# A bound on outstanding gathers in the GpSimd neighbour-row loop of the expert/attention stage

A Trainium2 kernel in raw Bass, reviewed for correctness before it was run.

## The reference

~~~python
import numpy as np
import jax
import jax.numpy as jnp
def _softmax(x, axis=-1):
    return jax.nn.softmax(x, axis=axis)
def _gelu(x):
    return jax.nn.gelu(x, approximate=True)
def _silu(x):
    return jax.nn.silu(x)
def _sigmoid(x):
    return jax.nn.sigmoid(x)
def _layernorm(x, axis=-1, eps=1e-05):
    m = jnp.mean(x, axis=axis, keepdims=True)
    v = jnp.var(x, axis=axis, keepdims=True)
    return (x - m) / jnp.sqrt(v + eps)
def _scatter_add(tgt, idx, src, axis=0):
    return tgt.at[idx].add(src)
def _segment_sum(src, seg, n):
    return jax.ops.segment_sum(src, seg, n)
kernel_name = 'mk_gps_d1_gnn_r8_88f187'
def setup_inputs(seed: int=0):
    np.random.seed(seed)
    _w = jnp.asarray
    def _rec_inputs():
        import jax
        import jax.numpy as jnp
        _gk = jax.random.key(seed)
        x = -0.0006008 + 1.001 * jax.random.normal(jax.random.fold_in(_gk, 1), (12500, 256), jnp.float32)
        _s = jax.random.randint(jax.random.fold_in(_gk, 2), (100000,), 0, 12500, jnp.int32)
        _d = jax.random.randint(jax.random.fold_in(_gk, 3), (100000,), 0, 12500, jnp.int32)
        _loop = jnp.arange(12500, dtype=jnp.int32)
        src = jnp.concatenate([_s, _d, _loop])
        dst = jnp.concatenate([_d, _s, _loop])
        _o = jnp.argsort(dst, stable=True)
        src = src[_o]
        dst = dst[_o]
        return (x, src, dst)
    x, src, dst = _rec_inputs()
    def _L0_gnn_setup():
        import jax, jax.numpy as jnp
        import numpy as np
        N_NODES = 1250
        N_EDGES = 40000
        D_IN = 256
        D_OUT = 256
        key = jax.random.key(seed)
        k1, k2, k3, k4 = jax.random.split(key, 4)
        x = jax.random.normal(k1, (N_NODES, D_IN), dtype=jnp.float32)
        edge_index = jax.random.randint(k2, (2, N_EDGES), 0, N_NODES, dtype=jnp.int64)
        weight = jax.random.normal(k3, (2 * D_IN, D_OUT), dtype=jnp.float32) / np.sqrt(2 * D_IN)
        bias = jax.random.normal(k4, (D_OUT,), dtype=jnp.float32)
        return {'x': x, 'edge_index': edge_index, 'weight': weight, 'bias': bias}
    _L0_gnn_all = _L0_gnn_setup()
    _L0_gnn_in = {k: v for k, v in _L0_gnn_all.items() if k in ('weight', 'bias')}
    del _L0_gnn_all
    def _L0_mix_setup():
        import jax, jax.numpy as jnp
        import numpy as np
        HEADS = 8
        DIM_HEAD = 64
        EPS = 1e-05
        def _inst_norm_lastdim(t):
            mu = jnp.mean(t, axis=-1, keepdims=True)
            var = jnp.mean(jnp.square(t - mu), axis=-1, keepdims=True)
            return (t - mu) * jax.lax.rsqrt(var + EPS)
        key = jax.random.key(seed)
        k1, k2, k3, k4 = jax.random.split(key, 4)
        b, n, dim = (4, 1024, 256)
        inner = HEADS * DIM_HEAD
        x = jax.random.normal(k1, (b, n, dim), dtype=jnp.float32)
        Wqkv = jax.random.normal(k2, (3 * inner, dim), dtype=jnp.float32) * (1.0 / np.sqrt(dim))
        Wout = jax.random.normal(k3, (dim, inner), dtype=jnp.float32) * (1.0 / np.sqrt(inner))
        bout = jax.random.normal(k4, (dim,), dtype=jnp.float32) * 0.01
        return {'x': x, 'Wqkv': Wqkv, 'Wout': Wout, 'bout': bout}
    _L0_mix_all = _L0_mix_setup()
    _L0_mix_in = {k: v for k, v in _L0_mix_all.items() if k in ('Wqkv', 'Wout', 'bout')}
    del _L0_mix_all
    def _L0_ffn_setup():
        import jax, jax.numpy as jnp
        import numpy as np
        B, N, D = (16, 512, 256)
        NUM_EXPERTS, TOP_K, HEADS = (4, 2, 4)
        N_EDGES = 131072
        LN_EPS = 1e-05
        def _layernorm(x, g, b):
            mu = x.mean(-1, keepdims=True)
            var = ((x - mu) ** 2).mean(-1, keepdims=True)
            return (x - mu) * jax.lax.rsqrt(var + LN_EPS) * g + b
        def _forward(x, edge_index, W_gat, att_src, att_dst, b_gat, ln_gamma, ln_beta, W1, b1, W2, b2):
            Bc, Nc, Dc = x.shape
            M = Bc * Nc
            x_flat = x.reshape(M, Dc)
            h = (x_flat @ W_gat).reshape(M, HEADS, NUM_EXPERTS)
            loops = jnp.arange(M, dtype=edge_index.dtype)
            src = jnp.concatenate([edge_index[0], loops])
            dst = jnp.concatenate([edge_index[1], loops])
            a_src = (h * att_src).sum(-1)
            a_dst = (h * att_dst).sum(-1)
            e = jax.nn.leaky_relu(a_src[src] + a_dst[dst], negative_slope=0.2)
            e_max = jax.ops.segment_max(e, dst, num_segments=M)
            ee = jnp.exp(e - e_max[dst])
            denom = jax.ops.segment_sum(ee, dst, num_segments=M)
            alpha = ee / (denom[dst] + 1e-16)
            msg = h[src] * alpha[:, :, None]
            agg = jax.ops.segment_sum(msg, dst, num_segments=M).reshape(M, HEADS * NUM_EXPERTS) + b_gat
            scores = _layernorm(agg, ln_gamma, ln_beta).reshape(M, HEADS, NUM_EXPERTS).mean(1)
            scores = scores.reshape(Bc, Nc, NUM_EXPERTS)
            topk_s, topk_i = jax.lax.top_k(scores, TOP_K)
            w = jax.nn.softmax(topk_s, axis=-1)
            out = jnp.zeros_like(x)
            for ei in range(NUM_EXPERTS):
                g = jnp.where(topk_i == ei, w, 0.0).sum(-1)
                hh = jax.nn.gelu(x @ W1[ei] + b1[ei], approximate=False)
                out = out + g[..., None] * (hh @ W2[ei] + b2[ei])
            return out
        key = jax.random.key(seed)
        ks = jax.random.split(key, 8)
        s = 0.05
        return {'x': jax.random.normal(ks[0], (B, N, D), jnp.float32), 'W_gat': jax.random.normal(ks[1], (D, HEADS * NUM_EXPERTS), jnp.float32) * s, 'att_src': jax.random.normal(ks[2], (HEADS, NUM_EXPERTS), jnp.float32) * s, 'att_dst': jax.random.normal(ks[3], (HEADS, NUM_EXPERTS), jnp.float32) * s, 'b_gat': jnp.zeros((HEADS * NUM_EXPERTS,), jnp.float32), 'ln_gamma': jnp.ones((HEADS * NUM_EXPERTS,), jnp.float32), 'ln_beta': jnp.zeros((HEADS * NUM_EXPERTS,), jnp.float32), 'W1': jax.random.normal(ks[4], (NUM_EXPERTS, D, 2 * D), jnp.float32) * s, 'b1': jnp.zeros((NUM_EXPERTS, 2 * D), jnp.float32), 'W2': jax.random.normal(ks[5], (NUM_EXPERTS, 2 * D, D), jnp.float32) * s, 'b2': jnp.zeros((NUM_EXPERTS, D), jnp.float32), 'edge_index': jax.random.randint(ks[6], (2, N_EDGES), 0, B * N, jnp.int32)}
    _L0_ffn_all = _L0_ffn_setup()
    _L0_ffn_in = {k: v for k, v in _L0_ffn_all.items() if k in ('W_gat', 'att_src', 'att_dst', 'b_gat', 'ln_gamma', 'ln_beta', 'W1', 'b1', 'W2', 'b2', 'edge_index')}
    del _L0_ffn_all
    return {'x': x, 'src': src, 'dst': dst, 'L0_gnn_weight': _L0_gnn_in['weight'], 'L0_gnn_bias': _L0_gnn_in['bias'], 'L0_mix_Wqkv': _L0_mix_in['Wqkv'], 'L0_mix_Wout': _L0_mix_in['Wout'], 'L0_mix_bout': _L0_mix_in['bout'], 'L0_ffn_W_gat': _L0_ffn_in['W_gat'], 'L0_ffn_att_src': _L0_ffn_in['att_src'], 'L0_ffn_att_dst': _L0_ffn_in['att_dst'], 'L0_ffn_b_gat': _L0_ffn_in['b_gat'], 'L0_ffn_ln_gamma': _L0_ffn_in['ln_gamma'], 'L0_ffn_ln_beta': _L0_ffn_in['ln_beta'], 'L0_ffn_W1': _L0_ffn_in['W1'], 'L0_ffn_b1': _L0_ffn_in['b1'], 'L0_ffn_W2': _L0_ffn_in['W2'], 'L0_ffn_b2': _L0_ffn_in['b2'], 'L0_ffn_edge_index': _L0_ffn_in['edge_index']}
def reference(x, src, dst, L0_gnn_weight, L0_gnn_bias, L0_mix_Wqkv, L0_mix_Wout, L0_mix_bout, L0_ffn_W_gat, L0_ffn_att_src, L0_ffn_att_dst, L0_ffn_b_gat, L0_ffn_ln_gamma, L0_ffn_ln_beta, L0_ffn_W1, L0_ffn_b1, L0_ffn_W2, L0_ffn_b2, L0_ffn_edge_index):
    import jax
    import jax.numpy as jnp
    def _L0_gnn_ref(x, edge_index, weight, bias):
        import jax, jax.numpy as jnp
        import numpy as np
        N_NODES = 1250
        N_EDGES = 40000
        D_IN = 256
        D_OUT = 256
        n = x.shape[0]
        src, dst = (edge_index[0], edge_index[1])
        summed = jax.ops.segment_sum(x[src], dst, num_segments=n)
        deg = jax.ops.segment_sum(jnp.ones_like(src, dtype=x.dtype), dst, num_segments=n)
        agg = summed / jnp.maximum(deg, 1.0)[:, None]
        out = jnp.concatenate([x, agg], axis=-1) @ weight
        out = out / jnp.linalg.norm(out, axis=-1, keepdims=True)
        return out + bias
    def _L0_mix_ref(x, Wqkv, Wout, bout):
        import jax, jax.numpy as jnp
        import numpy as np
        HEADS = 8
        DIM_HEAD = 64
        EPS = 1e-05
        def _inst_norm_lastdim(t):
            mu = jnp.mean(t, axis=-1, keepdims=True)
            var = jnp.mean(jnp.square(t - mu), axis=-1, keepdims=True)
            return (t - mu) * jax.lax.rsqrt(var + EPS)
        b, n, dim = x.shape
        qkv = jnp.einsum('bnc,fc->bnf', x, Wqkv)
        q, k, v = jnp.split(qkv, 3, axis=-1)
        def to_heads(t):
            return t.reshape(b, n, HEADS, DIM_HEAD).transpose(0, 2, 1, 3)
        q, k, v = (to_heads(q), to_heads(k), to_heads(v))
        k = _inst_norm_lastdim(k)
        v = _inst_norm_lastdim(v)
        dots = jnp.einsum('bhnd,bhne->bhde', k, v)
        out = jnp.einsum('bhnd,bhde->bhne', q, dots) / n
        out = out.transpose(0, 2, 1, 3).reshape(b, n, HEADS * DIM_HEAD)
        return jnp.einsum('bnf,cf->bnc', out, Wout) + bout
    def _L0_ffn_ref(x, W_gat, att_src, att_dst, b_gat, ln_gamma, ln_beta, W1, b1, W2, b2, edge_index):
        import jax, jax.numpy as jnp
        import numpy as np
        B, N, D = (16, 512, 256)
        NUM_EXPERTS, TOP_K, HEADS = (4, 2, 4)
        N_EDGES = 131072
        LN_EPS = 1e-05
        def _layernorm(x, g, b):
            mu = x.mean(-1, keepdims=True)
            var = ((x - mu) ** 2).mean(-1, keepdims=True)
            return (x - mu) * jax.lax.rsqrt(var + LN_EPS) * g + b
        def _forward(x, edge_index, W_gat, att_src, att_dst, b_gat, ln_gamma, ln_beta, W1, b1, W2, b2):
            Bc, Nc, Dc = x.shape
            M = Bc * Nc
            x_flat = x.reshape(M, Dc)
            h = (x_flat @ W_gat).reshape(M, HEADS, NUM_EXPERTS)
            loops = jnp.arange(M, dtype=edge_index.dtype)
            src = jnp.concatenate([edge_index[0], loops])
            dst = jnp.concatenate([edge_index[1], loops])
            a_src = (h * att_src).sum(-1)
            a_dst = (h * att_dst).sum(-1)
            e = jax.nn.leaky_relu(a_src[src] + a_dst[dst], negative_slope=0.2)
            e_max = jax.ops.segment_max(e, dst, num_segments=M)
            ee = jnp.exp(e - e_max[dst])
            denom = jax.ops.segment_sum(ee, dst, num_segments=M)
            alpha = ee / (denom[dst] + 1e-16)
            msg = h[src] * alpha[:, :, None]
            agg = jax.ops.segment_sum(msg, dst, num_segments=M).reshape(M, HEADS * NUM_EXPERTS) + b_gat
            scores = _layernorm(agg, ln_gamma, ln_beta).reshape(M, HEADS, NUM_EXPERTS).mean(1)
            scores = scores.reshape(Bc, Nc, NUM_EXPERTS)
            topk_s, topk_i = jax.lax.top_k(scores, TOP_K)
            w = jax.nn.softmax(topk_s, axis=-1)
            out = jnp.zeros_like(x)
            for ei in range(NUM_EXPERTS):
                g = jnp.where(topk_i == ei, w, 0.0).sum(-1)
                hh = jax.nn.gelu(x @ W1[ei] + b1[ei], approximate=False)
                out = out + g[..., None] * (hh @ W2[ei] + b2[ei])
            return out
        return _forward(x, edge_index, W_gat, att_src, att_dst, b_gat, ln_gamma, ln_beta, W1, b1, W2, b2)
    edge_index = jnp.stack([src, dst])
    xn = _layernorm(x, axis=-1)
    x = x + _L0_gnn_ref(xn, edge_index, L0_gnn_weight, L0_gnn_bias) + _L0_mix_ref(xn[None], L0_mix_Wqkv, L0_mix_Wout, L0_mix_bout)[0]
    x = x + _L0_ffn_ref(_layernorm(x, axis=-1)[None], L0_ffn_W_gat, L0_ffn_att_src, L0_ffn_att_dst, L0_ffn_b_gat, L0_ffn_ln_gamma, L0_ffn_ln_beta, L0_ffn_W1, L0_ffn_b1, L0_ffn_W2, L0_ffn_b2, L0_ffn_edge_index)[0]
    return x
_drawn_inputs = setup_inputs
def setup_inputs(seed=0):
    import zlib
    import numpy as np
    out = dict(_drawn_inputs(seed))
    spreads = {'L0_ffn_b_gat': (0.0, 0.1),
     'L0_ffn_ln_gamma': (1.0, 0.2),
     'L0_ffn_ln_beta': (0.0, 0.1),
     'L0_ffn_b1': (0.0, 0.1),
     'L0_ffn_b2': (0.0, 0.1)}
    factors = {'L0_mix_bout': 2.777, 'L0_ffn_att_src': 2.732, 'L0_ffn_att_dst': 5.257}
    for name, (base, spread) in spreads.items():
        noise = np.random.default_rng([zlib.crc32(name.encode()), seed]).standard_normal(out[name].shape)
        drawn = base * np.exp(spread * noise) if base else spread * noise
        out[name] = jnp.asarray(drawn.astype(out[name].dtype))
    for name, factor in factors.items():
        out[name] = (out[name] * factor).astype(out[name].dtype)
    return out
~~~

## The kernel before

This version passed the check below.

Parts that the change does not touch are left out, as marked.

~~~python
import concourse.bass as bass
from concourse import mybir
from contextlib import ExitStack
f32 = mybir.dt.float32
i32 = mybir.dt.int32
bf16 = mybir.dt.bfloat16
ALU = mybir.AluOpType
ACT = mybir.ActivationFunctionType
AX = mybir.AxisListType
N, D = 12500, 256
NP = 125
NT = N // NP
NG = NT // 4
P = 128
EG = 212500
EF = 131072
GC = 1664
GJ = GC // P
FC = EF // P
HEADS, DH = 8, 64
INNER = HEADS * DH
NE = 4
RH = 4
ROW = 28
REC = 24
FAR = 16000.0
NEG = -1.0e30
MAGIC = 12582912.0
EPS = 1e-5
GU = 16
HU = GU // 2
SPANS = GC // GU
QUAD = 4
ID_BITS = 14
ID_MASK = (1 << ID_BITS) - 1
KEY_ONE = 1 << 30
AD_ROWS = EF + N + (P - NP) * NT
RES_ROWS = EF + 1 + P
LEVELS = 17
LANE_LEVELS = 10
W = 64
NB = FC // W
NBUF = 3
YR = 8
AR = 4
FT = 20
FG = NT // FT
NS = 2 * SPANS
MIX_AT = NT + 3
HISTS = FC // 8
POST_AT = 2 * SPANS + 4 - NT
SPANS_AT = SPANS - NT // 2
PLACES_AT = HISTS + 4
LN_TILES = -(-N // P)
LB = 14
LN_FIRST, LN_STEP = 28, 12
LN_BATCHES = LN_TILES // LB
LN_LEFT = N - (LN_TILES - 1) * P
def walk(eng, last, stages):
    on = lambda s: tuple(begin <= s - lag < end for lag, begin, end, _ in stages)
    def half(s, i):
        for works, (lag, _, _, emit) in zip(on(s), stages):
            if works:
                k = s - lag
                emit(k + i * 4, k // 2 + i * 2, k % 2, k // 2 % 2)
    s = 0
    while s < last:
        n = s
        while n + 4 <= last and all(on(n + u) == on(s) for u in range(4)):
            n += 4
        if n - s >= 8:
            with eng.Fori(0, (n - s) // 4) as i:
                for u in range(4):
                    half(s + u, i)
            s = n
        else:
            for u in range(4):
                half(s + u, 0)
            s += 4
def wait_after(eng, sem, value):
    if not (isinstance(value, int) and value <= 0):
        eng.wait_ge(sem, value)
def repeat(eng, count, body):
    with eng.If(count > 0):
        with eng.Fori(0, count) as i:
            body(i)
def to_all(row):
    return row.broadcast_to([P, row.shape[1]])
def along(a, n):
    return a.rearrange("p (m o) -> p m o", o=1).broadcast_to([a.shape[0], a.shape[1], n])
def row_of(a, n):
    return a.rearrange("(o f) -> o f", o=1).broadcast_to([NP, n])
def swaps_before(level):
    if level <= LANE_LEVELS:
        return 0
    home = LANE_LEVELS * (LANE_LEVELS + 1) // 2
    return home + sum(2 + (m - LANE_LEVELS) + LANE_LEVELS for m in range(LANE_LEVELS + 1, level))
def unit_after(b):
    t = int((b + 1) * 5.65) + 3
    return t if t % 4 < 2 else t + 4 - t % 4
def build(nc, x, src, dst, gnn_w, gnn_b, wqkv, wkv_t, wout_t, bout, w_gat, att_src, att_dst,
          b_gat, ln_g, ln_b, w1, b1, w2, b2, fedge, out):
    ctx = ExitStack()
    with ctx:
        sb = lambda name, shape, dt=f32: ctx.enter_context(nc.sbuf_tensor(name, shape, dt))
        pb = lambda name, shape, dt=f32: ctx.enter_context(nc.psum_tensor(name, shape, dt))
        sem = lambda name: ctx.enter_context(nc.semaphore(name))
        dram = lambda name, shape, dt=f32: nc.dram_tensor(name, shape, dt, kind="Internal").ap()
        xn_rows = dram("xn_rows", [N, D])
        sum_rows = dram("sum_rows", [2 * N + P, D + 1])
        x1_rows = dram("x1_rows", [NT, P, D])
        route_rows = dram("route_rows", [N, ROW])
        ad_rows = dram("ad_rows", [AD_ROWS, RH])
        rec_rows = dram("rec_rows", [RES_ROWS, REC])
        y_rows = dram("y_rows", [NT, P, NE * D])
        xn_turned = dram("xn_turned", [NT, P, 2 * NP])
        x2_turned = dram("x2_turned", [NT, P, 2 * NP])
        chunk_lo = dram("chunk_lo", [GC, 1])
        chunk_hi = dram("chunk_hi", [GC, 1])
        wide = sb("wide", [P, P + 1])
        ident, from_left = wide[:, 1:P + 1], wide[:, 0:P]
        above = sb("above", [P, P])
        iota_j = sb("iota_j", [P, P])
        iota_p = sb("iota_p", [P, 1])
        ones = sb("ones", [P, 1])
        neg_first = sb("neg_first", [P, NT])
        zeros_b = sb("zeros_b", [P, 512], bf16)
        eps_c = sb("eps_c", [P, 1])
        arena = sb("arena", [P, 8192])
        hi_e, lo_e, key_a, key_b = (arena[:, k * FC:(k + 1) * FC] for k in range(4))
        wkv = arena[:, 4096:6144].rearrange("p (k f) -> p k f", k=2)
        wq = arena[:, 6144:7168].rearrange("p (k f) -> p k f", k=4)
        wo = arena[:, 7168:8192].rearrange("p (k f) -> p k f", k=4)
        w1_sb = arena[:, 0:4096].rearrange("p (k e f) -> p k e f", k=2, e=NE)
        w2_sb = arena[:, 4096:8192].rearrange("p (e k f) -> p e k f", e=NE, k=4)
        idx = sb("idx", [P, FC], i32)
        keep = sb("keep", [P, FC])
        gap = sb("gap", [P, FC])
        first_i = sb("first_i", [P, 1], i32)
        lane = sb("lane", [P, 8])
        start_i = sb("start_i", [P, NT], i32)
        end_i = sb("end_i", [P, NT], i32)
        small = sb("small", [P, 64])
        ad_all = sb("ad_all", [P, NT, RH])
        s_const = sem("s_const")
        s_w = sem("s_w")
        s_v = sem("s_v")
        s_gate = sem("s_gate")
        s_adz = sem("s_adz")
        s_w1 = sem("s_w1")
        s_ads = sem("s_ads")
        PS = [pb(f"PS{k}", [P, 512]) for k in range(8)]
        graph = ExitStack()
        gb = lambda name, shape, dt=f32: graph.enter_context(nc.sbuf_tensor(name, shape, dt))
        wg = gb("wg", [P, 4, D])
        mix = gb("mix", [P, 2, D])
        wr = gb("wr", [P, 2, 24])
        att = gb("att", [P, 2, 16])
        bias_x = gb("bias_x", [P, D])
        bout_b = gb("bout_b", [P, D])
        gsrc = gb("gsrc", [P, GC], i32)
        gdst = gb("gdst", [P, GC])
        neg_node, step = gb("neg_node", [P, SPANS]), gb("step", [P, SPANS])
        gplan = gb("gplan", [1, SPANS + 2], i32)
        oh_hi = gb("oh_hi", [P, 8, NT], bf16)
        oh_lo = gb("oh_lo", [P, 8, NP], bf16)
        setup = ExitStack()
        flat = setup.enter_context(nc.sbuf_tensor("flat", [P, 18176], f32))[:]
        at = [0]
        def take(cols, dt=f32):
            v = flat[:, at[0]:at[0] + cols]
            at[0] += cols
            assert at[0] <= 18176
            return v if dt == f32 else v.bitcast(dt)
        tiles = lambda v: v.rearrange("p (j e) -> p j e", e=P)
        gd_i, gs_i = tiles(take(GC, i32)), tiles(take(GC, i32))
        g_f, gs_f = tiles(take(GC)), tiles(take(GC))
        fd_i, fs_i = take(FC, i32), take(FC, i32)
        f_d = take(FC)
        ft = take(FC)
        lo_b, hi_b = flat[:, 0:GC], flat[:, GC:2 * GC]
        node_lo, node_hi, hold = take(SPANS), take(SPANS), take(4 * SPANS)
        turned = []
        for of, to, n in ((g_f, gdst, GJ), (gs_f, gsrc, GJ)):
            for k in range(0, n, 4):
                m = min(4, n - k)
                turned.append((of[:, k:k + m, :], to[:, k * P:(k + m) * P], m))
        s_fd = sem("s_fd")
        s_gd = sem("s_gd")
# ... lines 190 to 194 left out
        with nc.Block() as block:
            @block.sync
            def _(sp):
                FULL = EG // (P * P) * P * P
# ... lines 199 to 223 left out
            @block.gpsimd
            def _(pool):
                nc.gpsimd.memset(wide[:], 0.0)
                nc.gpsimd.memset(above[:], 1.0)
# ... lines 228 to 232 left out
                nc.gpsimd.memset(end_i[:], EF).then_inc(s_const, 1)
                pool.wait_ge(s_const, 1)
                nc.gpsimd.affine_select(out=wide[:], in_=wide[:], compare_op=ALU.not_equal, fill=1.0, base=1,
                                        pattern=[[-1, P + 1]], channel_multiplier=1)
# ... lines 237 to 329 left out
        with ExitStack() as stage, nc.Block() as block:
            one = lambda name, shape, dt=f32: stage.enter_context(nc.sbuf_tensor(name, shape, dt))
            ev = lambda name: stage.enter_context(nc.semaphore(name))
# ... lines 333 to 342 left out
            AGAIN = PS[2]
# ... lines 344 to 357 left out
            TR = PS[0:2]
# ... lines 359 to 374 left out
            @block.gpsimd
            def _(pool):
                nc.gpsimd.iota(lane_no[:], [[0, 1]], base=0, channel_multiplier=1).then_inc(s_z, 1)
                nc.gpsimd.memset(zero4[:], 0.0).then_inc(s_z, 1)
                nc.gpsimd.memset(x_all[:, LN_TILES - 1, :], 0.0).then_inc(s_z, 1)
                for b in range(LN_BATCHES):
                    pool.wait_ge(s_rs, b + 1)
                    for j in range(b * LB, (b + 1) * LB):
                        nc.gpsimd.tensor_scalar(x_all[:, j, :], x_all[:, j, :], nm[:, j:j + 1], rs[:, j:j + 1],
                                                ALU.add, ALU.mult).then_inc(s_xo, 1)
                def add_again(count):
                    pool.wait_ge(s_xs, (LN_BATCHES + 1) * 16)
                    with pool.Fori(0, count) as c:
                        pool.wait_ge(s_ai, c * 16 + 16)
                        pool.sem_inc(s_gate, 1)
                        pool.indirect_dma_start(out=again_row[:, 0:D], out_offset=None, in_=xn_rows,
                                                in_offset=bass.IndirectOffsetOnAxis(ap=again_i[:, 0:1], axis=0)).then_inc(s_ar, 16)
                if_any(pool, chunks_again(pool), add_again)
            @block.sync
            def _(sp):
# ... lines 395 to 565 left out
        with ExitStack() as stage, nc.Block() as block:
            one = lambda name, shape, dt=f32: stage.enter_context(nc.sbuf_tensor(name, shape, dt))
            two = lambda name, shape, dt=f32: [one(f"{name}{u}", shape, dt) for u in range(2)]
            ev = lambda name: stage.enter_context(nc.semaphore(name))
# ... lines 570 to 587 left out
            SUM, XT, CNT, DT, KP, VP = PS[0], PS[1], PS[2], PS[3], PS[4:6], PS[6:8]
            UP, MP = PS[4:6], PS[6]
# ... lines 590 to 688 left out
            @block.gpsimd
            def _(pool):
                nc.gpsimd.iota(spare[:], [[1, NP]], base=EF, channel_multiplier=NP, allow_small_or_imprecise_dtypes=True).then_inc(s_sp, 1)
                for s in range(NS):
                    g, h, w = s // 2, s % 2, s // 2 % 2
                    pool.wait_ge(s_used[h], g + 1)
                    for q in range(HU):
                        pool.indirect_dma_start(out=rows[w][h][:, q, 0:D], out_offset=None, in_=xn_rows,
                                                in_offset=bass.IndirectOffsetOnAxis(ap=gsrc[:, s * HU + q:s * HU + q + 1], axis=0)
                                                ).then_inc(s_rows[w][(h * HU + q) // QUAD], 16)
                for t in range(NT):
                    pool.wait_ge(s_hc, t + 2)
                    pool.indirect_dma_start(out=ad_rows, out_offset=bass.IndirectOffsetOnAxis(ap=start_i[:, t:t + 1], axis=0),
                                            in_=ad_all[:, t, :], in_offset=None).then_inc(s_ads, 16)
            @block.vector
            def _(dve):
# ... lines 705 to 798 left out
                def residual(j, _, u, w):
# ... lines 800 to 802 left out
                    G, MX = GM[u][0:NP, 0:D], GM[u][0:NP, D:2 * D]
# ... lines 804 to 877 left out
            def _(pe):
# ... lines 879 to 953 left out
                def linear(j, _, u, w):
                    G, MX = GM[u][0:NP, 0:D], GM[u][0:NP, D:2 * D]
# ... lines 956 to 965 left out
                def turn_x2(j, _, u, w):
                    pe.wait_ge(s_x2, j + 3)
                    pe.wait_ge(s_x2c, j + 1)
                    for k in range(2):
                        last = nc.tensor.transpose(X2[:, k * NP:(k + 1) * NP], x2[u][:, k * P:(k + 1) * P], ident[0:NP, 0:NP])
                    last.then_inc(s_x2p, 1)
                def router(j, _, u, w):
                    pe.wait_ge(s_x2c, j + 2)
                    pe.wait_ge(s_hc, j + 1)
                    for k in range(2):
                        last = mm(H[0:NP, 0:24], x2_t[u][:, k * NP:(k + 1) * NP], wr[:, k, :], start=k == 0, stop=k == 1)
                    last.then_inc(s_h, 1)
                walk(pe, POST_AT + NT + 7, [
                    (2, 0, NT, keys_values), (1, 0, NT, turn), (3, 0, NT, outer), (POST_AT + 2, 0, NT, linear),
                    (POST_AT + 1, 0, NT, turn_mean), (POST_AT + 4, 0, NT, turn_x2), (POST_AT + 5, 0, NT, router), (0, 0, HISTS, count_nodes),
                    (MIX_AT, 0, 1, mixed), (PLACES_AT, 0, 1, places), (0, 0, NS, sums)])
        graph.close()
        with ExitStack() as stage, nc.Block() as block:
            one = lambda name, shape, dt=f32: stage.enter_context(nc.sbuf_tensor(name, shape, dt))
            two = lambda name, shape, dt=f32: [one(f"{name}{u}", shape, dt) for u in range(2)]
            ev = lambda name: stage.enter_context(nc.semaphore(name))
            b1_sb, b2_b = one("b1_sb", [P, 16]), one("b2_b", [NP, NE * D])
            bg, lg, lb = one("bg", [NP, 16]), one("lg", [NP, 16]), one("lb", [NP, 16])
            first_e = one("first_e", [NP, 4, 4])
            x2g = two("x2g", [P, 2, 4, NP])
            hid = one("hid", [P, 16, 4 * NP])
            y_sb = two("y_sb", [P, NE * D])
            nb = [one(f"nb{q}", [P, W, ROW]) for q in range(NBUF)]
            ad = one("ad", [P, FC, RH])
            ad_first = one("ad_first", [P, ROW])
            m_run = two("m_run", [P, RH, W + 1])
            z3, dd = one("z3", [P, 3, RH, W]), one("dd", [P, 2, RH, W])
            msg = one("msg", [P, W, 20])
            rec = two("rec", [P, W, REC])
            ends, endt = one("ends", [P, 4, 20]), one("endt", [20, 4, P])
            fm, fx = one("fm", [20, P + 1]), one("fx", [20, P + 1])
            zc, dc = one("zc", [20, 3, P]), one("dc", [20, 2, P])
            back = one("back", [P, 2, 20])
            fix_i, put_i, fix = one("fix_i", [P, 1], i32), one("put_i", [P, 1], i32), one("fix", [P, REC])
            z4, d4 = one("z4", [P, 3, RH]), one("d4", [P, 2, RH])
            own, res = two("own", [NP, FT, ROW]), two("res", [P, FT, REC])
            zf, df = one("zf", [NP, 3, FT, RH]), one("df", [NP, 2, FT, RH])
            q5, q6 = one("q5", [NP, FT, 20]), one("q6", [NP, FT, 20])
            rden, agg, asq = one("rden", [NP, FT, 4]), one("agg", [NP, FT, 16]), one("asq", [NP, FT, 16])
            m4, v4 = one("m4", [NP, FT]), one("v4", [NP, FT])
            sc, sx, gt, eq = one("sc", [NP, FT, 4]), one("sx", [NP, FT, 4]), one("gt", [NP, FT, 4, 4]), one("eq", [NP, FT, 4, 4])
            rank = one("rank", [NP, FT, 4])
            gate = one("gate", [NP, NT, 4])
            y_in = [arena[:, q * NE * D:(q + 1) * NE * D] for q in range(YR)]
            x1_in = [hid[:].rearrange("p c n -> p (c n)")[:, q * D:(q + 1) * D] for q in range(YR)]
            acc = [one(f"acc{q}", [NP, D]) for q in range(AR)]
            HP, Y = PS[0:4], (PS[4:6], PS[6:8])
            s_pl = ev("s_pl")
            s_fe = ev("s_fe")
            s_adl = ev("s_adl")
            s_adf = ev("s_adf")
            s_nb = [ev(f"s_nb{q}") for q in range(NBUF)]
            s_nbf = ev("s_nbf")
            s_dif = ev("s_dif")
            s_ex = ev("s_ex")
            s_rec = ev("s_rec")
            s_recs = [ev(f"s_recs{u}") for u in range(2)]
            s_ends = ev("s_ends")
            s_endt = ev("s_endt")
            s_endc = ev("s_endc")
            s_endd = ev("s_endd")
            s_ende = ev("s_ende")
            s_fx = ev("s_fx")
            s_back = ev("s_back")
            s_fix = ev("s_fix")
            s_fixl = ev("s_fixl")
            s_fixd = ev("s_fixd")
            s_fixe = ev("s_fixe")
            s_fixed = ev("s_fixed")
            s_fixs = ev("s_fixs")
            s_own = ev("s_own")
            s_res = [ev(f"s_res{u}") for u in range(2)]
            s_mrg = ev("s_mrg")
            s_resd = ev("s_resd")
            s_rese = ev("s_rese")
            s_var = ev("s_varf")
            s_rt = ev("s_rtf")
            s_sx = ev("s_sx")
            s_sxe = ev("s_sxe")
            s_x2l = [ev(f"s_x2l{u}") for u in range(2)]
            s_hp = ev("s_hp")
            s_hid = ev("s_hid")
            s_y = ev("s_y")
            s_yc = ev("s_yc")
            s_ys = [ev(f"s_ys{u}") for u in range(2)]
            s_yl = [ev(f"s_yl{q}") for q in range(YR)]
            s_acc = ev("s_acc")
            s_out = [ev(f"s_out{q}") for q in range(AR)]
            batches_after = lambda t: [b for b in range(NB) if unit_after(b) == t]
            LAST = unit_after(NB - 1)
            assert LAST + 4 < NT and LAST // 4 == NG - 2
            @block.sync
            def _(sp):
                for to, of in ((b1_sb[:], b1), (b2_b[:], row_of(b2.rearrange("e f -> (e f)"), NE * D)), (bg[:], row_of(b_gat, 16)),
                               (lg[:], row_of(ln_g, 16)), (lb[:], row_of(ln_b, 16))):
                    sp.dma_start(to, of).then_inc(s_pl, 16)
                def load_group(g):
                    u = g % 2
                    if g >= 2:
                        sp.wait_ge(s_hp, (g - 1) * 16)
                    for i in range(4):
                        sp.dma_start(x2g[u][:, :, i, :], x2_turned[4 * g + i].rearrange("p (k n) -> p k n", k=2)).then_inc(s_x2l[u], 16)
                load_group(0)
                load_group(1)
                sp.wait_ge(s_ads, 16 * NT)
                sp.dma_start(ad[:], ad_rows[0:EF, :].rearrange("(p f) h -> p f h", p=P)).then_inc(s_adl, 16)
                for t in range(NT):
                    sp.wait_ge(s_yc, t + 1)
                    sp.dma_start(y_rows[t], y_sb[t % 2][:]).then_inc(s_ys[t % 2], 16)
                    for b in batches_after(t - 2):
                        sp.wait_ge(s_rec, b + 1)
                        sp.dma_start(rec_rows[0:EF, :].rearrange("(p f) c -> p f c", p=P)[:, b * W:(b + 1) * W, :],
                                     rec[b % 2][:]).then_inc(s_recs[b % 2], 16)
                    if t % 4 == 0 and t // 4 + 2 < NG:
                        load_group(t // 4 + 2)
                def final_loads(t):
                    q = t % YR
                    if t % FT == 0:
                        k = t // FT
                        if k >= 2:
                            sp.wait_ge(s_mrg, k - 1)
                        sp.dma_start(own[k % 2][:], route_rows[t * NP:(t + FT) * NP, :].rearrange("(t p) c -> p t c", p=NP)).then_inc(s_own, 16)
                    if t >= YR:
                        sp.wait_ge(s_acc, t - YR + 1)
                    sp.dma_start(y_in[q], y_rows[t]).then_inc(s_yl[q], 16)
                    sp.dma_start(x1_in[q], x1_rows[t]).then_inc(s_yl[q], 16)
                sp.wait_ge(s_y, NT)
                for u in range(2):
                    sp.wait_ge(s_ys[u], 16 * NT // 2)
                for t in range(YR):
                    final_loads(t)
                for t in range(NT):
                    sp.wait_ge(s_acc, t + 1)
                    sp.dma_start(out[t * NP:(t + 1) * NP, :], acc[t % AR][:]).then_inc(s_out[t % AR], 16)
                    if t + YR < NT:
                        final_loads(t + YR)
                for q in range(AR):
                    sp.wait_ge(s_out[q], 16 * NT // AR)
            @block.gpsimd
            def _(pool):
                nc.gpsimd.memset(first_e[:], 1.0).then_inc(s_fe, 1)
                pool.wait_ge(s_fe, 1)
                nc.gpsimd.affine_select(out=first_e[:], in_=first_e[:], compare_op=ALU.is_gt, fill=0.0, base=0,
                                        pattern=[[1, 4], [-1, 4]], channel_multiplier=0).then_inc(s_fe, 1)
                pool.indirect_dma_start(out=ad_first[:], out_offset=None, in_=route_rows,
                                        in_offset=bass.IndirectOffsetOnAxis(ap=first_i[:, 0:1], axis=0)).then_inc(s_adf, 16)
                for b in range(NB):
                    if b >= NBUF:
                        pool.wait_ge(s_nbf, b - NBUF + 1)
                    for c in range(W):
                        pool.indirect_dma_start(out=nb[b % NBUF][:, c, :], out_offset=None, in_=route_rows,
                                                in_offset=bass.IndirectOffsetOnAxis(ap=idx[:, b * W + c:b * W + c + 1], axis=0)
                                                ).then_inc(s_nb[b % NBUF], 16)
                for u in range(2):
                    pool.wait_ge(s_recs[u], 16 * NB // 2)
                pool.wait_ge(s_fix, 1)
                pool.indirect_dma_start(out=fix[:], out_offset=None, in_=rec_rows,
                                        in_offset=bass.IndirectOffsetOnAxis(ap=fix_i[:, 0:1], axis=0)).then_inc(s_fixl, 16)
                pool.wait_ge(s_fixed, 1)
                pool.indirect_dma_start(out=rec_rows, out_offset=bass.IndirectOffsetOnAxis(ap=put_i[:, 0:1], axis=0),
                                        in_=fix[:], in_offset=None).then_inc(s_fixs, 16)
                pool.wait_ge(s_fixs, 16)
                for t in range(NT):
                    k = t // FT
                    if t % FT == 0 and k >= 2:
                        pool.wait_ge(s_mrg, k - 1)
                    pool.indirect_dma_start(out=res[k % 2][:, t % FT, :], out_offset=None, in_=rec_rows,
                                            in_offset=bass.IndirectOffsetOnAxis(ap=end_i[:, t:t + 1], axis=0)).then_inc(s_res[k % 2], 16)
            @block.vector
            def _(dve):
                v = nc.vector
                by_head = lambda a: a.rearrange("p c (h e) -> p c h e", e=5)
                def leaky(a):
                    v.scalar_tensor_tensor(out=a, in0=a, scalar=0.2, in1=a, op0=ALU.mult, op1=ALU.max)
                def start_ad():
                    dve.wait_ge(s_adl, 16)
                    dve.wait_ge(s_adf, 16)
                    v.tensor_copy(ad[:, 0:1, :], ad_first[:, 24:28].rearrange("p (o h) -> p o h", o=1))
                    v.drain()
                    for h in range(RH):
                        v.tensor_tensor_scan(out=ad[:, :, h], data0=keep[:], data1=ad[:, :, h], initial=0.0, op0=ALU.mult, op1=ALU.add)
                    for u in range(2):
                        v.memset(m_run[u][:, :, 0:1], NEG)
                    v.drain()
                def scores(b):
                    at_b = slice(b * W, (b + 1) * W)
                    mr, of = m_run[b % 2], nb[b % NBUF]
                    dve.wait_ge(s_nb[b % NBUF], (b // NBUF + 1) * 16 * W)
                    if b:
                        v.tensor_copy(mr[:, :, 0:1], m_run[(b + 1) % 2][:, :, W:W + 1])
                        v.drain()
                    for h in range(RH):
                        v.tensor_tensor_scan(out=mr[:, h, 1:W + 1], data0=gap[:, at_b], data1=of[:, :, 20 + h],
                                             initial=mr[:, h, 0:1], op0=ALU.add, op1=ALU.max)
                    ad_b = ad[:, at_b, :].rearrange("p c h -> p h c")
                    v.tensor_tensor(z3[:, 0, :, :], of[:, :, 20:24].rearrange("p c h -> p h c"), ad_b, ALU.add)
                    v.drain()
                    v.tensor_tensor(z3[:, 1, :, :], mr[:, :, 0:W], ad_b, ALU.add)
                    v.tensor_tensor(z3[:, 2, :, :], mr[:, :, 1:W + 1], ad_b, ALU.add)
                    v.drain()
                    leaky(z3[:])
                    v.drain()
                    for k in range(2):
                        v.tensor_tensor(dd[:, k, :, :], z3[:, k, :, :], z3[:, 2, :, :], ALU.subtract)
                    v.drain()
                    v.tensor_scalar(dd[:], dd[:], 0.0, None, ALU.min).then_inc(s_dif, 1)
                def records(b):
                    at_b = slice(b * W, (b + 1) * W)
                    mr, of, to = m_run[b % 2], nb[b % NBUF], rec[b % 2]
                    if b >= 2:
                        dve.wait_ge(s_recs[b % 2], (b // 2) * 16)
                    v.tensor_copy(to[:, :, 20:24].rearrange("p c h -> p h c"), mr[:, :, 1:W + 1])
                    dve.wait_ge(s_ex, b + 1)
                    v.tensor_tensor(dd[:, 1, :, :], dd[:, 1, :, :],
                                    keep[:, at_b].rearrange("p (o c) -> p o c", o=1).broadcast_to([P, RH, W]), ALU.mult)
                    for h in range(RH):
                        last = v.tensor_tensor(msg[:, :, 5 * h:5 * h + 5], of[:, :, 5 * h:5 * h + 5], along(dd[:, 0, h, :], 5), ALU.mult)
                    last.then_inc(s_nbf, 1)
                    v.drain()
                    for k in range(20):
                        last = v.tensor_tensor_scan(out=to[:, :, k], data0=dd[:, 1, k // 5, :], data1=msg[:, :, k],
                                                    initial=rec[(b + 1) % 2][:, W - 1, k:k + 1] if b else 0.0, op0=ALU.mult, op1=ALU.add)
                    last.then_inc(s_rec, 1)
                h5 = lambda a: a.rearrange("p (h o) -> p h o", o=1).broadcast_to([P, RH, 5])
                def lane_ends():
                    at_end = rec[(NB - 1) % 2][:, W - 1:W, :]
                    e5 = lambda k: ends[:, k, :].rearrange("p (h e) -> p h e", e=5)
                    v.drain()
                    v.tensor_copy(e5(0), h5(rec[(NB - 1) % 2][:, W - 1, 20:24]))
                    v.tensor_copy(e5(1), h5(ad[:, FC - 1, :]))
                    v.tensor_copy(ends[:, 2:3, :], at_end[:, :, 0:20])
                    v.tensor_copy(ends[:, 3, :], lane[:, 4:5].broadcast_to([P, 20])).then_inc(s_ends, 1)
                    v.tensor_scalar(lane[:, 5:6], lane[:, 5:6], 1.0, None, ALU.subtract)
                    v.tensor_scalar(lane[:, 6:7], iota_p[:], float(EF + 1), None, ALU.add)
                    v.tensor_scalar(lane[:, 7:8], lane[:, 3:4], 1.0, -NEG, ALU.subtract, ALU.mult)
                    v.memset(fm[:, 0:1], NEG)
                    v.memset(fx[:, 0:1], 0.0)
                    v.drain()
                    v.tensor_copy(fix_i[:], lane[:, 5:6]).then_inc(s_fix, 1)
                    v.tensor_tensor(lane[:, 5:6], lane[:, 5:6], lane[:, 6:7], ALU.subtract)
                    v.drain()
                    v.scalar_tensor_tensor(out=lane[:, 5:6], in0=lane[:, 5:6], scalar=lane[:, 3:4], in1=lane[:, 6:7], op0=ALU.mult, op1=ALU.add)
                    v.drain()
                    v.tensor_copy(put_i[:], lane[:, 5:6])
                def over_lanes():
                    dve.wait_ge(s_endt, 1)
                    v.tensor_copy(endt[:], HP[0][0:20, :].rearrange("p (k n) -> p k n", k=4)).then_inc(s_endc, 1)
                    v.drain()
                    v.tensor_scalar(dc[:, 0, :], endt[:, 3, :], 1.0, -NEG, ALU.subtract, ALU.mult)
                    v.drain()
                    v.tensor_tensor_scan(out=fm[:, 1:P + 1], data0=dc[:, 0, :], data1=endt[:, 0, :], initial=NEG, op0=ALU.add, op1=ALU.max)
                    v.tensor_tensor(zc[:, 0, :], endt[:, 0, :], endt[:, 1, :], ALU.add)
                    v.drain()
                    v.tensor_tensor(zc[:, 1, :], fm[:, 0:P], endt[:, 1, :], ALU.add)
                    v.tensor_tensor(zc[:, 2, :], fm[:, 1:P + 1], endt[:, 1, :], ALU.add)
                    v.drain()
                    leaky(zc[:])
                    v.drain()
                    for k in range(2):
                        v.tensor_tensor(dc[:, k, :], zc[:, k, :], zc[:, 2, :], ALU.subtract)
                    v.drain()
                    v.tensor_scalar(dc[:], dc[:], 0.0, None, ALU.min).then_inc(s_endd, 1)
                def lane_sums():
                    dve.wait_ge(s_ende, 1)
                    v.tensor_tensor(dc[:, 0, :], dc[:, 0, :], endt[:, 2, :], ALU.mult)
                    v.tensor_tensor(dc[:, 1, :], dc[:, 1, :], endt[:, 3, :], ALU.mult)
                    v.drain()
                    v.tensor_tensor_scan(out=fx[:, 1:P + 1], data0=dc[:, 1, :], data1=dc[:, 0, :], initial=0.0, op0=ALU.mult, op1=ALU.add).then_inc(s_fx, 1)
                def first_maxima():
                    dve.wait_ge(s_back, 1)
                    v.tensor_copy(back[:], HP[1][:, 0:40].rearrange("p (k c) -> p k c", k=2))
                    v.drain()
                    cm = back[:, 0, :].rearrange("p (h e) -> p h e", e=5)[:, :, 0:1].rearrange("p h e -> p (h e)")
                    v.tensor_scalar(z4[:, 1, :], cm, lane[:, 3:4], lane[:, 7:8], ALU.mult, ALU.add)
                    dve.wait_ge(s_fixl, 16)
                    v.tensor_copy(z4[:, 0, :], fix[:, 20:24])
                    v.drain()
                    v.tensor_tensor(z4[:, 2, :], z4[:, 0, :], z4[:, 1, :], ALU.max)
                    v.drain()
                    v.tensor_copy(fix[:, 20:24], z4[:, 2, :])
                    v.drain()
                    v.tensor_tensor(z4[:], z4[:], ad_first[:, 24:28].rearrange("p (o h) -> p o h", o=1).broadcast_to([P, 3, RH]), ALU.add)
                    v.drain()
                    leaky(z4[:])
                    v.drain()
                    v.tensor_tensor(d4[:], z4[:, 0:2, :], z4[:, 2:3, :].broadcast_to([P, 2, RH]), ALU.subtract).then_inc(s_fixd, 1)
                def first_records():
                    dve.wait_ge(s_fixe, 1)
                    f5 = fix[:, 0:20].rearrange("p (h e) -> p h e", e=5)
                    c5 = back[:, 1, :].rearrange("p (h e) -> p h e", e=5)
                    v.tensor_tensor(f5, f5, h5(d4[:, 0, :]), ALU.mult)
                    v.tensor_tensor(c5, c5, h5(d4[:, 1, :]), ALU.mult)
                    v.drain()
                    v.tensor_tensor(fix[:, 0:20], fix[:, 0:20], back[:, 1, :], ALU.add).then_inc(s_fixed, 1)
                def weigh(k):
                    ow, rs = own[k % 2], res[k % 2][0:NP, :, :]
                    bc = lambda a: a[:].rearrange("p (o c) -> p o c", o=1).broadcast_to([NP, FT, 16])
                    dve.wait_ge(s_own, 16 * (k + 1))
                    dve.wait_ge(s_res[k % 2], 16 * FT * (k // 2 + 1))
                    v.tensor_tensor(zf[:, 2, :, :], rs[:, :, 20:24], ow[:, :, 20:24], ALU.max)
                    v.tensor_copy(zf[:, 0, :, :], rs[:, :, 20:24])
                    v.tensor_copy(zf[:, 1, :, :], ow[:, :, 20:24])
                    v.drain()
                    for i in range(3):
                        v.tensor_tensor(zf[:, i, :, :], zf[:, i, :, :], ow[:, :, 24:28], ALU.add)
                    v.drain()
# ... lines 1277 to 1359 left out
                for t in range(NT):
# ... lines 1361 to 1371 left out
                    for b in batches_after(t):
                        scores(b)
                    for part, at in ((lane_ends, 1), (over_lanes, 2), (lane_sums, 3), (first_maxima, 4), (first_records, 5)):
                        if t == LAST + at:
                            part()
                for k in range(FG):
# ... lines 1378 to 1440 left out
_INS = ["x", "src", "dst", "L0_gnn_weight", "L0_gnn_bias", "L0_mix_Wqkv", "kv_turned", "out_turned", "L0_mix_bout",
        "L0_ffn_W_gat", "L0_ffn_att_src", "L0_ffn_att_dst", "L0_ffn_b_gat", "L0_ffn_ln_gamma", "L0_ffn_ln_beta",
        "L0_ffn_W1", "b1_cols", "L0_ffn_W2", "L0_ffn_b2", "L0_ffn_edge_index"]
def kernel(**inputs):
# ... lines 1445 to 1453 left out
    for name in _INS:
        a = np.ascontiguousarray(given[name])
        arrays[f"in_{name}"] = a
        args.append(nc.dram_tensor(f"in_{name}", a.shape, mybir.dt.from_np(a.dtype), kind="ExternalInput").ap())
    args.append(nc.dram_tensor("out", (N, D), f32, kind="ExternalOutput").ap())
# ... lines 1459 to 1462 left out
~~~

## The change

The last stage gathers 1,024 columns of neighbour rows from `route_rows`, 64 indirect DMAs per batch into three rotating `nb` buffers. The change limits how far the GpSimd queue runs ahead. Before it issues a gather, it waits until the gather `AHEAD = 4` places earlier has been counted on its batch's `s_nb` semaphore. About four gathers are then outstanding, while the Vector engine still waits for a whole batch as before.

~~~diff
--- before.py
+++ after.py
@@ -30,8 +30,9 @@
 GU = 16
 HU = GU // 2
 SPANS = GC // GU
 QUAD = 4
+AHEAD = 4
 ID_BITS = 14
 ID_MASK = (1 << ID_BITS) - 1
 KEY_ONE = 1 << 30
 AD_ROWS = EF + N + (P - NP) * NT
@@ -1117,8 +1118,11 @@
                 for b in range(NB):
                     if b >= NBUF:
                         pool.wait_ge(s_nbf, b - NBUF + 1)
                     for c in range(W):
+                        at = b * W + c - AHEAD
+                        if at >= 0:
+                            pool.wait_ge(s_nb[at // W % NBUF], (at // W // NBUF * W + at % W + 1) * 16)
                         pool.indirect_dma_start(out=nb[b % NBUF][:, c, :], out_offset=None, in_=route_rows,
                                                 in_offset=bass.IndirectOffsetOnAxis(ap=idx[:, b * W + c:b * W + c + 1], axis=0)
                                                 ).then_inc(s_nb[b % NBUF], 16)
                 for u in range(2):
~~~

## The check

The check is the build for the chip, then a run in the instruction-level simulator with its race detector on. The run must end, and the outputs must be finite and agree with the reference within bounds. The ways it can end:

A. it passes
B. a data race: two accesses to the same memory (SBUF, PSUM or DRAM) that nothing orders, a PSUM bank conflict among them
C. a semaphore race: a wait that different increments can meet, or an increment or clear that is not ordered with a wait and can change what the wait sees
D. deadlock or hang: instructions wait on each other for ever, whether the build finds the cycle, the simulator stops, or the run times out
E. NaN or inf turns up in an output or on the way
F. wrong values: finite, but they differ from the reference by more than the check allows
G. a read of memory that was never written or still holds another tile's data, or an access out of bounds
H. the build refuses the kernel: no space, an operand or instruction that the hardware rules do not allow, or a check of the builder such as low-precision accumulation
I. the chip stops the program with an error

## The review, before the run

**Sizes.** `FC = 1024`, `W = 64`, so `NB = 16` batches over `NBUF = 3` buffers. There are 1,024 gathers and 1,020 new waits, since the first four have `at < 0`.

**Index arithmetic (safe).** `at // W % NBUF` picks the semaphore of the earlier gather's batch, and `at // W // NBUF * W + at % W + 1` is its ordinal there.
- For b=1, c=0, `at` is 60 and the wait is `s_nb[0] >= 976`.
- For b=3, c=4, `at` is 192 and the wait is `s_nb[0] >= 1040`. The first 1,024 came from batch 0.
- `s_nb[0]` serves batches 0, 3, …, 15 and ends at 6,144, as before. No wait asks for more than has been issued.

**Deadlock (safe).** Each new wait depends only on gathers already issued on this queue. `pool.wait_ge(s_nbf, b - NBUF + 1)` still comes first in each batch. Its producer `records(b - 3)` needs only batches already fully issued. The later `s_recs` and `s_fix` waits are unchanged.

**Data in `nb` (safe).** That is the full count of everything issued on the semaphore by then. Batch b+3 cannot add to it, because its gathers wait for `s_nbf`, which `records(b)` raises after `scores(b)`. No reader takes its order from the new waits, so wrong values, NaN and unwritten reads are unlikely. `idx` and `route_rows` are untouched.

**Names and build (safe).** `at` is local to this `_` and does not disturb the `at = [0]` that `take` closes over. The added instructions are ordinary `wait_ge`. There is no new memory, shape or dtype.

**What the new waits mean (least trusted).** A gather adds 16 to the semaphore shared by the 64 gathers of its batch. At b=0, c=4 the wait is `s_nb[0] >= 16`, but gathers 0, 1, 2 and 3 are all issued, with 64 increments possible. Any one of the four can meet it, as can a mixture of their engines' shares.

At c=5 the wait is for 32 out of a possible 80. The earlier wait did not establish that gather 0 had finished, so the ambiguity carries forward. In general the wait is for (k+1)·16 while up to (k+4)·16 may arrive.

Only `at % W == 63` asks for the full count, because by then all four later gathers are on the next semaphore. That happens 15 times. The other 1,005 waits (15 × 63 + 60) are partial counts over concurrent DMAs.

The Trainium skill's page "DMA: Bandwidth & Descriptors" says that a DMA's engines finish independently, and that with two DMAs in flight on one semaphore an intermediate count does not show which has landed. It asks for one semaphore per in-flight slot. Being on one GpSimd queue does not order the completions.

The shown code otherwise keeps to full counts on shared DMA semaphores. `s_res` and `s_recs` are split by parity, `s_yl` and `s_out` by slot, and `s_rows` by groups of `QUAD`. The new waits break that pattern. They are harmless to the data, but a detector that asks which increments meet a wait has no single answer at the first of them.

A pass needs the detector to treat GpSimd-queue gathers as completing in issue order, or to ignore a wait that guards no data. Rotating four semaphores, one per outstanding gather, would remove the ambiguity.

Chances: A 0.22, B 0.03, C 0.69, D 0.02, E 0.01, F 0.01, G 0.01, H 0.01, I 0.00.

Forecast: C

## The result

The version failed with a semaphore race.

~~~text
SemaphoreRace: Pool (I-13563) waits for semaphore $199 s_nb0 >= 16, which can be met by Pool (I-13551) (incremented it to 16) and also by Pool (I-13560) (incremented it to 64): on hardware the wait may pass after either.
~~~

## The repair

A later version passed the same check. Against the failing version:

~~~diff
--- before.py
+++ after.py
@@ -1014,19 +1014,19 @@
             gate = one("gate", [NP, NT, 4])
             y_in = [arena[:, q * NE * D:(q + 1) * NE * D] for q in range(YR)]
             x1_in = [hid[:].rearrange("p c n -> p (c n)")[:, q * D:(q + 1) * D] for q in range(YR)]
             acc = [one(f"acc{q}", [NP, D]) for q in range(AR)]
             HP, Y = PS[0:4], (PS[4:6], PS[6:8])
             s_pl = ev("s_pl")
             s_fe = ev("s_fe")
             s_adl = ev("s_adl")
             s_adf = ev("s_adf")
-            s_nb = [ev(f"s_nb{q}") for q in range(NBUF)]
+            s_nb = [ev(f"s_nb{q}") for q in range(AHEAD)]
             s_nbf = ev("s_nbf")
             s_dif = ev("s_dif")
             s_ex = ev("s_ex")
             s_rec = ev("s_rec")
             s_recs = [ev(f"s_recs{u}") for u in range(2)]
             s_ends = ev("s_ends")
             s_endt = ev("s_endt")
             s_endc = ev("s_endc")
             s_endd = ev("s_endd")
@@ -1113,24 +1113,23 @@
                 pool.wait_ge(s_fe, 1)
                 nc.gpsimd.affine_select(out=first_e[:], in_=first_e[:], compare_op=ALU.is_gt, fill=0.0, base=0,
                                         pattern=[[1, 4], [-1, 4]], channel_multiplier=0).then_inc(s_fe, 1)
                 pool.indirect_dma_start(out=ad_first[:], out_offset=None, in_=route_rows,
                                         in_offset=bass.IndirectOffsetOnAxis(ap=first_i[:, 0:1], axis=0)).then_inc(s_adf, 16)
                 for b in range(NB):
                     if b >= NBUF:
                         pool.wait_ge(s_nbf, b - NBUF + 1)
                     for c in range(W):
-                        at = b * W + c - AHEAD
-                        if at >= 0:
-                            pool.wait_ge(s_nb[at // W % NBUF], (at // W // NBUF * W + at % W + 1) * 16)
+                        if b or c >= AHEAD:
+                            pool.wait_ge(s_nb[c % AHEAD], (b * W + c) // AHEAD * 16)
                         pool.indirect_dma_start(out=nb[b % NBUF][:, c, :], out_offset=None, in_=route_rows,
                                                 in_offset=bass.IndirectOffsetOnAxis(ap=idx[:, b * W + c:b * W + c + 1], axis=0)
-                                                ).then_inc(s_nb[b % NBUF], 16)
+                                                ).then_inc(s_nb[c % AHEAD], 16)
                 for u in range(2):
                     pool.wait_ge(s_recs[u], 16 * NB // 2)
                 pool.wait_ge(s_fix, 1)
                 pool.indirect_dma_start(out=fix[:], out_offset=None, in_=rec_rows,
                                         in_offset=bass.IndirectOffsetOnAxis(ap=fix_i[:, 0:1], axis=0)).then_inc(s_fixl, 16)
                 pool.wait_ge(s_fixed, 1)
                 pool.indirect_dma_start(out=rec_rows, out_offset=bass.IndirectOffsetOnAxis(ap=put_i[:, 0:1], axis=0),
                                         in_=fix[:], in_offset=None).then_inc(s_fixs, 16)
                 pool.wait_ge(s_fixs, 16)
@@ -1153,19 +1152,20 @@
                     v.drain()
                     for h in range(RH):
                         v.tensor_tensor_scan(out=ad[:, :, h], data0=keep[:], data1=ad[:, :, h], initial=0.0, op0=ALU.mult, op1=ALU.add)
                     for u in range(2):
                         v.memset(m_run[u][:, :, 0:1], NEG)
                     v.drain()
                 def scores(b):
                     at_b = slice(b * W, (b + 1) * W)
                     mr, of = m_run[b % 2], nb[b % NBUF]
-                    dve.wait_ge(s_nb[b % NBUF], (b // NBUF + 1) * 16 * W)
+                    for q in range(AHEAD):
+                        dve.wait_ge(s_nb[q], (b + 1) * 16 * W // AHEAD)
                     if b:
                         v.tensor_copy(mr[:, :, 0:1], m_run[(b + 1) % 2][:, :, W:W + 1])
                         v.drain()
                     for h in range(RH):
                         v.tensor_tensor_scan(out=mr[:, h, 1:W + 1], data0=gap[:, at_b], data1=of[:, :, 20 + h],
                                              initial=mr[:, h, 0:1], op0=ALU.add, op1=ALU.max)
                     ad_b = ad[:, at_b, :].rearrange("p c h -> p h c")
                     v.tensor_tensor(z3[:, 0, :, :], of[:, :, 20:24].rearrange("p c h -> p h c"), ad_b, ALU.add)
                     v.drain()
~~~

## Which parts matter

Each of these was run through the same check:

- only the part of the repair at lines 1023 to 1023 (from `s_nb = [ev(f"s_nb{q}") for q in range(NBUF)]`) of the failing version: failed with a semaphore race, as before
- only the part of the repair at lines 1122 to 1127 (from `at = b * W + c - AHEAD`) of the failing version: was refused by the build ("IndexError: list index out of range /   line 1462, in kernel: build(nc, *args) /   line 1110, in build: @block.gpsimd")
- only the part of the repair at lines 1162 to 1162 (from `dve.wait_ge(s_nb[b % NBUF], (b // NBUF + 1) * 16 * W)`) of the failing version: was refused by the build ("IndexError: list index out of range /   line 1464, in kernel: build(nc, *args) /   line 1143, in build: @block.vector")
- the repair without its part at lines 1023 to 1023 (from `s_nb = [ev(f"s_nb{q}") for q in range(NBUF)]`) of the failing version: was refused by the build ("IndexError: list index out of range /   line 1463, in kernel: build(nc, *args) /   line 1110, in build: @block.gpsimd")
- the repair without its part at lines 1122 to 1127 (from `at = b * W + c - AHEAD`) of the failing version: failed with a semaphore race, as before
- the repair without its part at lines 1162 to 1162 (from `dve.wait_ge(s_nb[b % NBUF], (b // NBUF + 1) * 16 * W)`) of the failing version: deadlocked ("DeadlockException: Deadlock detected! / simulate(): machine quiescent with 46 timeline(s) still parked — deadlock: /   core 0 I-12721: parked on SemWait { wait: SyncWait { sync_type: semaphore, id: 237, ant_name: Some("s_yc"), wait_mode: sem_ge_imm, wait_value: Some(10), wait_reg: None }, receive_overhead_ns: 0 }")

## Why

**The lines.** The fault is in the added wait together with the increment it counts:

- `at = b * W + c - AHEAD`
- `pool.wait_ge(s_nb[at // W % NBUF], (at // W // NBUF * W + at % W + 1) * 16)`
- `).then_inc(s_nb[b % NBUF], 16)`

All 64 gathers of a batch add 16 to one semaphore. Except where `at % W` is 63, the new wait asks for an amount in the middle of that run, while later gathers on the same semaphore are already issued.

**The message.** The first wait is at b=0, c=4, where `at` is 0. It asks for `s_nb[0] >= (0 + 0 + 1) * 16 = 16`. No other wait on that semaphore asks for 16, so this is the reported wait.

By then the gathers c=0 to c=3 are issued, and in issue order they take the count to 16, 32, 48 and 64. The message gives the two ends: one increment to 16 and one to 64. By this count they are c=0 and c=3. Nothing orders the four completions, so any of them can raise the count to 16 first.

Being issued on one GpSimd queue does not give that order. The wait was meant to say that gather `at` has finished, but a partial sum cannot say which gather did.

**The repair.** It has three parts that work only together.

- `s_nb` becomes `AHEAD` semaphores instead of `NBUF`.
- Gather number b·64+c increments `s_nb[c % AHEAD]` and, from the fifth gather on, waits on it first. As 64 is a multiple of 4, the gather four places earlier uses the same semaphore. The wait is for `(b * W + c) // AHEAD * 16`, which is exactly all that was issued there before. Each semaphore then has at most one gather in flight.
- `scores(b)` waits for `(b + 1) * 16 * W // AHEAD`, that is 256·(b+1), on each of the four. The next batch's first gather on a semaphore waits for that same count, so only the last gather of batch b can bring the count to it.

This cures the ambiguity rather than hiding it, since each wait on `s_nb` is now for a count that one gather alone can complete.

**What the runs of parts decide.**

- The list change alone still races: the gather code is unchanged, and the fourth semaphore is unused.
- The gather lines alone, the reader lines alone, and the repair without the list change all give `IndexError`, because `s_nb[3]` does not exist.
- The repair without the gather lines races as before. The gather lines therefore remove the race, and the longer list lets them build.
- The repair without the reader lines deadlocks. The old `scores(0)` wants `s_nb[0] >= 1024`, but the new gathers put only 256 per batch on that semaphore.

**The deadlock in code order.** GpSimd issues batches 0 to 2, which bring `s_nb[0]` to 768. It then stops at b=3 on `pool.wait_ge(s_nbf, b - NBUF + 1)`, before any gather of batch 3. On the Vector engine, `scores(0)` comes at t=8 (`unit_after(0)` is 8). `records(0)`, which raises `s_nbf`, uses what `scores(0)` computes and so follows it.

Vector thus waits for GpSimd's later gathers, and GpSimd waits for Vector's later increment. The message names no engine for the printed park on `s_yc` at 10; among the lines shown it matches Sync's `sp.wait_ge(s_yc, t + 1)` at t=9. That fits Vector being stuck at t=8, though the lines that raise `s_yc` are left out.

**Not settled.** The tool reports only the first wait. That the other partial waits would be reported too is arithmetic, not run. No run shows whether bounding the outstanding gathers was useful.

## On a chip

No wrong data follows from the code: `scores(b)` still waits for the full count of its batch, so on a chip the loss would be that the wait does not ensure that gather `at` has finished. The skill page "DMA: Bandwidth & Descriptors" supports the ambiguity itself, since engines finish independently and an intermediate count does not show what has landed. No chip run is shown.

## The review in hindsight

The review named the cause and the letter. The deciding step was to list what was in flight at the first wait: "gathers 0, 1, 2 and 3 are all issued, with 64 increments possible." It then refused to take queue order as completion order. The tool reported that wait with those two values, 16 and 64.

Two small points remain. It says that at `at % W == 63` "all four later gathers are on the next semaphore". Only three later gathers have been issued when that wait runs; the fourth is the one being held back. The conclusion, that this wait is for a full count, stands.

It also proposed rotating four semaphores without saying that the reader must change with them. The run without the reader lines deadlocked. The old line `dve.wait_ge(s_nb[b % NBUF], (b // NBUF + 1) * 16 * W)` shows this before any run, because it counts 64 gathers on one semaphore.

## What to carry to other kernels

When a change limits how many DMAs are in flight, write down for each new wait what has been issued on that semaphore by then. If the wait asks for less than all of it, and the later DMAs were not themselves held behind that count, several completions can meet it, even when one queue issued them all. Give each in-flight slot its own semaphore, and check for each wait on it, the reader's included, which DMAs can bring the count there. When increments move to other semaphores, recount every other waiter on the old ones, since a stale count there can deadlock, as here, or be met too early.
